# A change to a kernel

A Trainium2 kernel in raw Bass. Each change is traced through the code before it is run; then its result is given, and at the end why.

## The inputs

The reference program's inputs, by name, type and shape:

~~~text
L0_attn_x: float32 [1, 4096, 256]
L0_attn_w_q: float32 [256, 256]
L0_attn_w_k: float32 [256, 256]
L0_attn_w_v: float32 [256, 256]
L0_attn_w_o: float32 [256, 256]
L0_ffn_w_gate: float32 [704, 256]
L0_ffn_w_up: float32 [704, 256]
L0_ffn_w_down: float32 [256, 704]
~~~

## The kernel

This version passes the check below. Parts that the changes do not touch are left out, as marked.

~~~python
from contextlib import ExitStack
import concourse.bass as bass
from concourse import mybir
F32 = mybir.dt.float32
BF16 = mybir.dt.bfloat16
U32 = mybir.dt.uint32
ALU = mybir.AluOpType
ACT = mybir.ActivationFunctionType
AX = mybir.AxisListType
P = 128
TOK = 4096
E = 256
KE = E // P
NT = TOK // P
HEADS = 16
HD = E // HEADS
INNER = 704
BLOCK = 16
XB = E // BLOCK
HB = INNER // BLOCK
HALF = INNER // 2
WG = 88
NG = INNER // WG
KI = 6
LAST = INNER - 5 * P
EPS = 1e-5
NP = 3
Q_RUNS = [(0, 0, 3), (3, 0, 2), (5, 0, 1)]
K_RUNS = [(0, 0, 1), (1, 0, 1), (2, 0, 1), (3, 1, 1), (4, 1, 1), (5, 2, 1)]
ROWS = HD * 6
SHIFT = 2
QB = 512
NQB = TOK // QB
QT = QB // P
KT = TOK // P
UNITS = HEADS * NQB
VW = 32
EXPONENT = 0x7F800000
MAGIC = 1.5 * 2.0 ** 22
NUDGE = 1.0 - 2.0 ** -22
def wait(engine, sem, value):
    if not isinstance(value, int) or value > 0:
        engine.wait_ge(sem, value)
def blocks(ap):
    return ap.rearrange("p (b k) -> p b k", k=BLOCK)
class Quant:
    STEPS = 7
    def __init__(self, src, n, amax, scale, inv, t, e, codes, step, done, base):
        self.src, self.n, self.amax, self.scale, self.inv = src, n, amax, scale, inv
        self.t, self.e, self.codes, self.step, self.done, self.base = t, e, codes, step, done, base
    def spread(self, ap):
        return ap.unsqueeze(2).to_broadcast([ap.shape[0], self.n, BLOCK])
def quantise(v, *quants):
    for k in range(Quant.STEPS + 1):
        for q in quants:
            if k:
                v.wait_ge(q.step, q.base + k)
            if k == 0:
                ins = v.tensor_reduce(q.amax, blocks(q.src), AX.X, ALU.max, apply_absolute_value=True)
            elif k == 1:
                ins = v.tensor_scalar(q.scale, q.amax, 1.0 / 6.0, 1e-12, ALU.mult, ALU.max)
            elif k == 2:
                ins = v.reciprocal(q.inv, q.scale)
            elif k == 3:
                ins = v.scalar_tensor_tensor(blocks(q.t), blocks(q.src), NUDGE, q.spread(q.inv),
                                             ALU.mult, ALU.mult)
            elif k == 4:
                ins = v.tensor_scalar(q.e.bitcast(U32), q.t.bitcast(U32), EXPONENT, None, ALU.bitwise_and)
            elif k == 5:
                ins = v.tensor_scalar(q.e, q.e, 1.0, MAGIC, ALU.max, ALU.mult)
            elif k == 6:
                ins = v.tensor_tensor(q.t, q.t, q.e, ALU.add)
            else:
                ins = v.tensor_tensor(q.codes, q.t, q.e, ALU.subtract)
            ins.then_inc(q.step if k < Quant.STEPS else q.done, 1)
class Layout:
    pass
def memory(nc, ctx):
    m = Layout()
    def sb(name, shape, dt=F32):
        return ctx.enter_context(nc.sbuf_tensor(name, shape, dt))
    m.x = sb("x", [P, NT, E])
    m.ident = sb("ident", [P, P])
    m.w_gu = sb("w_gu", [P, KE, 2 * INNER])
    m.w_dn = sb("w_dn", [P, KI, E])
    m.v = sb("v", [P, KT, HEADS, HD])
    m.y = sb("y", [P, UNITS, QT, HD])
    m.stats = sb("stats", [P, NT, 6])
    m.mean = sb("mean", [P, NT, 2])
    m.rstd = sb("rstd", [P, NT])
    return m
def prepare(nc, m, w_gate, w_up, w_down, x_in, ident_in):
    with ExitStack() as ctx:
        def sb(name, shape, dt=F32):
            return ctx.enter_context(nc.sbuf_tensor(name, shape, dt))
        wg = sb("wp_g", [WG, NG, E])
        wu = sb("wp_u", [WG, NG, E])
        wd = sb("wp_d", [P, KE, INNER])
        nb = NG * XB
        amax = sb("wp_amax", [P, nb])
        inv = sb("wp_inv", [P, nb])
        scale = [sb(f"wp_scale{i}", [P, nb]) for i in range(3)]
        t = sb("wp_t", [P, NG * E])
        e = sb("wp_e", [P, NG * E])
        r = sb("wp_r", [P, NG * E])
        ps = ctx.enter_context(nc.psum_tensor("wp_ps", [P, 4, 4 * P], F32))
        s_load = [ctx.enter_context(nc.semaphore(f"wp_load{i}")) for i in range(4)]
        s_x = ctx.enter_context(nc.semaphore("wp_x"))
        s_step = ctx.enter_context(nc.semaphore("wp_step"))
        s_code = ctx.enter_context(nc.semaphore("wp_code"))
        s_quant = ctx.enter_context(nc.semaphore("wp_quant"))
        s_turn = ctx.enter_context(nc.semaphore("wp_turn"))
        s_copy = ctx.enter_context(nc.semaphore("wp_copy"))
        block = ctx.enter_context(nc.Block())
        mats = [(wg, WG, NG * XB), (wu, WG, NG * XB), (wd, P, KE * HB)]
        turns = []
        for g in range(NG):
            for k in range(KE):
                turns.append((0, wg[:, g, k * P:(k + 1) * P], WG, P, m.w_gu[:, k, g * WG:(g + 1) * WG]))
        for g in range(NG):
            for k in range(KE):
                turns.append((1, wu[:, g, k * P:(k + 1) * P], WG, P,
                              m.w_gu[:, k, INNER + g * WG:INNER + (g + 1) * WG]))
        for c in range(KI):
            n = P if c < KI - 1 else LAST
            for o in range(KE):
                turns.append((2, wd[:, o, c * P:c * P + n], P, n, m.w_dn[0:n, c, o * P:(o + 1) * P]))
        @block.sync
        def _(sp):
            sp.dma_start(wg[:], w_gate.rearrange("(g p) k -> p g k", p=WG)).then_inc(s_load[0], 16)
            sp.dma_start(wu[:], w_up.rearrange("(g p) k -> p g k", p=WG)).then_inc(s_load[1], 16)
            sp.dma_start(wd[:], w_down.rearrange("(g p) k -> p g k", p=P)).then_inc(s_load[2], 16)
            sp.dma_start(m.ident[:], ident_in).then_inc(s_load[3], 16)
            sp.dma_start(m.x[:], x_in.rearrange("(t p) k -> p t k", p=P)).then_inc(s_x, 16)
        @block.vector
        def _(v):
            for i, (w, rows, n) in enumerate(mats):
                v.wait_ge(s_load[i], 16)
                if i:
                    v.wait_ge(s_quant, i)
                quantise(v, Quant(w[:].rearrange("p g k -> p (g k)"), n, amax[0:rows, 0:n],
                                  scale[i][0:rows, 0:n], inv[0:rows, 0:n], t[0:rows, 0:n * BLOCK],
                                  e[0:rows, 0:n * BLOCK], r[0:rows, 0:n * BLOCK], s_step, s_code,
                                  Quant.STEPS * i))
            v.wait_ge(s_x, 16)
            for n in range(NT):
                v.bn_stats(m.stats[:, n, :], m.x[:, n, :])
        @block.gpsimd
        def _(g):
            for i, (w, rows, n) in enumerate(mats):
                g.wait_ge(s_code, i + 1)
                g.tensor_tensor(blocks(w[:].rearrange("p g k -> p (g k)")), blocks(r[0:rows, 0:n * BLOCK]),
                                scale[i][0:rows, 0:n].unsqueeze(2).to_broadcast([rows, n, BLOCK]),
                                ALU.mult).then_inc(s_quant, 1)
        @block.tensor
        def _(pe):
            pe.wait_ge(s_load[3], 16)
            for n, (i, src, rows, cols, _) in enumerate(turns):
                pe.wait_ge(s_quant, i + 1)
                if n >= 4:
                    pe.wait_ge(s_copy, n - 3)
                pe.transpose(ps[0:cols, n % 4, 0:rows], src, m.ident[0:rows, 0:rows]).then_inc(s_turn, 1)
        @block.scalar
        def _(a):
            for n, (_, _, rows, cols, dst) in enumerate(turns):
                a.wait_ge(s_turn, n + 1)
                a.copy(dst, ps[0:cols, n % 4, 0:rows]).then_inc(s_copy, 1)
def layernorm_stats(nc, m, name):
    with ExitStack() as ctx:
        root = ctx.enter_context(nc.sbuf_tensor(name + "_root", [P, NT], F32))
        s_step = ctx.enter_context(nc.semaphore(name + "_step"))
        s_var = ctx.enter_context(nc.semaphore(name + "_var"))
        s_root = ctx.enter_context(nc.semaphore(name + "_root"))
        block = ctx.enter_context(nc.Block())
        @block.vector
        def _(v):
            for t in range(NT):
                v.bn_aggr(m.mean[:, t, :], m.stats[:, t, :]).then_inc(s_step, 1)
            v.wait_ge(s_step, NT)
            v.tensor_scalar(root[:], m.mean[:, :, 1], EPS, None, ALU.add).then_inc(s_var, 1)
            v.wait_ge(s_root, 1)
            v.reciprocal(m.rstd[:], root[:]).then_inc(s_step, 1)
        @block.scalar
        def _(a):
            a.wait_ge(s_var, 1)
            a.activation(root[:], root[:], ACT.Sqrt).then_inc(s_root, 1)
def ffn(nc, m, name, out=None):
    with ExitStack() as ctx:
        def sb(n, shape, dt=F32):
            return ctx.enter_context(nc.sbuf_tensor(f"{name}_{n}", shape, dt))
        def sem(n):
            return ctx.enter_context(nc.semaphore(f"{name}_{n}"))
        xn = sb("xn", [P, E])
        x_t, x_e, x_r, x_q = (sb(n, [P, E]) for n in ("x_t", "x_e", "x_r", "x_q"))
        x_amax, x_inv = sb("x_amax", [P, XB]), sb("x_inv", [P, XB])
        x_scale = sb("x_scale", [P, XB])
# ... lines 197 to 199 left out
        h_t, h_e, h_r, h_q = (sb(n, [P, INNER]) for n in ("h_t", "h_e", "h_r", "h_q"))
        h_amax, h_inv = sb("h_amax", [P, HB]), sb("h_inv", [P, HB])
        h_scale = sb("h_scale", [P, HB])
        h_turned = sb("h_turned", [P, KI, P])
        ps_x = ctx.enter_context(nc.psum_tensor(name + "_ps_x", [P, 512], F32))
        ps_gu = ctx.enter_context(nc.psum_tensor(name + "_ps_gu", [P, 4, 512], F32))
        ps_h = ctx.enter_context(nc.psum_tensor(name + "_ps_h", [P, 2, 512], F32))
        ps_d = ctx.enter_context(nc.psum_tensor(name + "_ps_d", [P, 512], F32))
        s_x_step, s_h_step, s_xn = sem("x_step"), sem("h_step"), sem("xn")
        s_x_codes, s_x_quant, s_x_turn, s_x_copy = (sem("x_" + n) for n in ("codes", "quant", "turn", "copy"))
        s_gate, s_up, s_silu, s_h = sem("gate"), sem("up"), sem("silu"), sem("h")
        s_h_codes, s_h_quant, s_h_turn, s_h_copy = (sem("h_" + n) for n in ("codes", "quant", "turn", "copy"))
        s_down, s_added, s_out = sem("down"), sem("added"), sem("out")
        block = ctx.enter_context(nc.Block())
        gate = ps_gu[:, 0:2, 0:HALF]
        up = ps_gu[:, 2:4, 0:HALF]
        @block.vector
        def _(v):
            def normalise(i):
                v.tensor_scalar(xn[:], m.x[:, i, :], m.mean[:, i, 0:1], m.rstd[:, bass.ds(i, 1)],
                                ALU.subtract, ALU.mult).then_inc(s_xn, 1)
            def x_codes(i):
                v.wait_ge(s_xn, i + 1)
                wait(v, s_x_quant, i)
                return Quant(xn[:], XB, x_amax[:], x_scale[:], x_inv[:], x_t[:], x_e[:], x_r[:],
                             s_x_step, s_x_codes, Quant.STEPS * i)
            def hidden(i):
                v.wait_ge(s_silu, i + 1)
                v.wait_ge(s_up, i + 1)
                v.tensor_tensor(h[:].rearrange("p (a b) -> p a b", a=2), up,
                                silu[:].rearrange("p (a b) -> p a b", a=2), ALU.mult).then_inc(s_h, 1)
            def h_codes(i):
                v.wait_ge(s_h, i + 1)
                wait(v, s_h_quant, i)
                return Quant(h[:], HB, h_amax[:], h_scale[:], h_inv[:], h_t[:], h_e[:], h_r[:],
                             s_h_step, s_h_codes, Quant.STEPS * i)
            def add(i):
                v.wait_ge(s_down, i + 1)
                v.scalar_tensor_tensor(m.x[:, i, :], ps_d[:, 0:E], 0.5, m.x[:, i, :],
                                       ALU.mult, ALU.add).then_inc(s_added, 1)
                if out is None:
                    v.wait_ge(s_added, i + 1)
                    v.bn_stats(m.stats[:, i, :], m.x[:, i, :])
            for i in range(2):
                normalise(i)
                quantise(v, x_codes(i))
            normalise(2)
            hidden(0)
            quantise(v, h_codes(0), x_codes(2))
            normalise(3)
            hidden(1)
            quantise(v, h_codes(1), x_codes(3))
            normalise(4)
            with v.Fori(2, NT - 3) as i:
                hidden(i)
                quantise(v, h_codes(i), x_codes(i + 2))
                add(i - 2)
                normalise(i + 3)
            for i in range(NT - 3, NT):
                hidden(i)
                if i == NT - 3:
                    quantise(v, h_codes(i), x_codes(i + 2))
                else:
                    quantise(v, h_codes(i))
                add(i - 2)
            add(NT - 2)
            add(NT - 1)
        @block.gpsimd
        def _(g):
            def scaled(dst, codes, scale, n):
                return g.tensor_tensor(blocks(dst), blocks(codes),
                                       scale.unsqueeze(2).to_broadcast([P, n, BLOCK]), ALU.mult)
            def x_quant(i):
                g.wait_ge(s_x_codes, i + 1)
                wait(g, s_x_turn, i)
                scaled(x_q[:], x_r[:], x_scale[:], XB).then_inc(s_x_quant, 1)
            def h_quant(i):
                g.wait_ge(s_h_codes, i + 1)
                wait(g, s_h_turn, i)
                scaled(h_q[:], h_r[:], h_scale[:], HB).then_inc(s_h_quant, 1)
            x_quant(0)
            x_quant(1)
            h_quant(0)
            x_quant(2)
            with g.Fori(1, NT - 2) as i:
                h_quant(i)
                x_quant(i + 2)
            h_quant(NT - 2)
            h_quant(NT - 1)
        @block.tensor
        def _(pe):
            def turn_x(i):
                pe.wait_ge(s_x_quant, i + 1)
                wait(pe, s_x_copy, i)
                for k in range(KE):
                    mm = pe.transpose(ps_x[:, k * P:(k + 1) * P], x_q[:, k * P:(k + 1) * P], m.ident[:])
                mm.then_inc(s_x_turn, 1)
# ... lines 297 to 372 left out
        if out is not None:
            @block.sync
            def _(sp):
                with sp.Fori(0, NT) as i:
                    sp.wait_ge(s_added, i + 1)
                    sp.dma_start(out[i, :, :], m.x[:, i, :]).then_inc(s_out, 16)
                sp.wait_ge(s_out, 16 * NT)
def project(nc, m, wqkv, cos_in, sin_in, q_parts, k_parts):
    with ExitStack() as ctx:
        def sb(n, shape, dt=F32):
            return ctx.enter_context(nc.sbuf_tensor("pj_" + n, shape, dt))
        def sem(n):
            return ctx.enter_context(nc.semaphore("pj_" + n))
        G = E // P
        J = 2 * G
        w = sb("w", [P, KE, 3 * E])
        xn = sb("xn", [P, QT, E])
        x_turned = sb("x_turned", [P, QT, KE, P])
        cos, sin = sb("cos", [P, NT, HD]), sb("sin", [P, NT, HD])
        straight, crossed, rot = (sb(n, [P, 2, 2 * E]) for n in ("straight", "crossed", "rot"))
        rest = sb("rest", [P, J, QB])
        parts = sb("parts", [P, J, NP, QB], BF16)
        ps_x = ctx.enter_context(nc.psum_tensor("pj_ps_x", [P, 512], F32))
        ps_v = ctx.enter_context(nc.psum_tensor("pj_ps_v", [P, 512], F32))
        ps_qk = ctx.enter_context(nc.psum_tensor("pj_ps_qk", [P, 2, 2 * E], F32))
        ps_job = ctx.enter_context(nc.psum_tensor("pj_ps_job", [P, J, QB], F32))
        s_load, s_norm, s_turn, s_copy, s_qkv, s_vcopy = (
            sem(n) for n in ("load", "norm", "turn", "copy", "qkv", "vcopy"))
        s_prod, s_rot, s_rturn, s_p0, s_rest, s_p1, s_p2 = (
            sem(n) for n in ("prod", "rot", "rturn", "p0", "rest", "p1", "p2"))
        s_put = [sem(f"put{j}") for j in range(J)]
        block = ctx.enter_context(nc.Block())
        def heads(ap):
            return ap.rearrange("p (h d) -> p h d", d=HD)
        def pairs(ap, which):
            return ap.rearrange("p (h i two) -> p h i two", two=2, i=HD // 2)[:, :, :, which]
        @block.sync
        def _(sp):
            sp.dma_start(w[:], wqkv.rearrange("(k p) n -> p k n", p=P)).then_inc(s_load, 16)
            sp.dma_start(cos[:], cos_in).then_inc(s_load, 16)
            sp.dma_start(sin[:], sin_in).then_inc(s_load, 16)
            with sp.Fori(0, NQB) as c:
                for j in range(J):
                    sp.wait_ge(s_p2, J * c + j + 1)
                    dst = (q_parts, k_parts)[j // G]
                    sp.dma_start(dst[c, j % G], parts[:, j, :, :]).then_inc(s_put[j], 16)
            for j in range(J):
                sp.wait_ge(s_put[j], 16 * NQB)
        @block.tensor
        def _(pe):
            def turn_x(n, t):
                pe.wait_ge(s_norm, n + 1)
                wait(pe, s_copy, n)
                for k in range(KE):
                    mm = pe.transpose(ps_x[:, k * P:(k + 1) * P], xn[:, t, k * P:(k + 1) * P], m.ident[:])
                mm.then_inc(s_turn, 1)
# ... lines 429 to 439 left out
            def turn_rot(n, t, c):
                pe.wait_ge(s_rot, n + 1)
                if t == 0:
                    wait(pe, s_rest, J * c)
                for j in range(J):
                    mm = pe.transpose(ps_job[:, j, t * P:(t + 1) * P], rot[:, t % 2, j * P:(j + 1) * P],
                                      m.ident[:])
                mm.then_inc(s_rturn, 1)
            def chunk(c, first=False, last=False):
                for t in range(QT):
                    n = QT * c + t
                    qkv(n, t)
                    if not (last and t == QT - 1):
                        turn_x(n + 1, (t + 1) % QT)
                    if not (first and t == 0):
                        turn_rot(n - 1, (t - 1) % QT, c if t else c - 1)
            pe.wait_ge(s_load, 48)
            turn_x(0, 0)
            chunk(0, first=True)
            with pe.Fori(1, NQB - 1) as c:
# ... lines 460 to 463 left out
        def _(v):
            def normalise(n, t):
                wait(v, s_turn, n - QT + 1)
                v.tensor_scalar(xn[:, t, :], m.x[:, n, :], m.mean[:, n, 0:1], m.rstd[:, bass.ds(n, 1)],
                                ALU.subtract, ALU.mult).then_inc(s_norm, 1)
# ... lines 469 to 484 left out
            def chunk(c, first=False, last=False):
                for t in range(QT):
                    n = QT * c + t
                    if not (last and t >= QT - 2):
                        normalise(n + 2, (t + 2) % QT)
                    rotate(n, t)
                    if t == 0 and not first:
                        rests(c - 1)
            v.wait_ge(s_load, 48)
            for n in range(2):
                normalise(n, n)
            chunk(0, first=True)
# ... lines 497 to 501 left out
        def _(g):
            def add(n, t):
                b = t % 2
                g.wait_ge(s_prod, n + 1)
                wait(g, s_rturn, n - 1)
                g.tensor_tensor(rot[:, b, :], straight[:, b, :], crossed[:, b, :], ALU.add).then_inc(s_rot, 1)
            def third(c, j):
                g.wait_ge(s_p1, J * c + j + 1)
                g.tensor_tensor(parts[:, j, 2, :], rest[:, j, :], parts[:, j, 1, :],
                                ALU.subtract).then_inc(s_p2, 1)
            def chunk(c, first=False):
                for t in range(QT):
                    add(QT * c + t, t)
                    if not first:
                        if t in (1, 2):
                            third(c - 1, 2 * t - 2)
                            third(c - 1, 2 * t - 1)
            chunk(0, first=True)
            with g.Fori(1, NQB) as c:
                chunk(c)
            for j in range(J):
                third(NQB - 1, j)
# ... lines 524 to 540 left out
            def chunk(c, first=False, last=False):
                for t in range(QT):
                    n = QT * c + t
                    if not (last and t == QT - 1):
                        copy_x(n + 1, (t + 1) % QT)
                    copy_v(n)
                    if not first:
                        if t == 0:
                            for j in range(J):
                                first_part(c - 1, j)
                        elif t < 3:
                            second_part(c - 1, 2 * t - 2)
                            second_part(c - 1, 2 * t - 1)
# ... lines 554 to 562 left out
def attend(nc, m, q_parts, k_parts):
    with ExitStack() as ctx:
        def sb(n, shape, dt=F32):
            return ctx.enter_context(nc.sbuf_tensor("at_" + n, shape, dt))
        def sem(n):
            return ctx.enter_context(nc.semaphore("at_" + n))
        keys = sb("keys", [P, 2, TOK], BF16)
# ... lines 570 to 575 left out
        shift = sb("shift", [P, 32], BF16)
# ... lines 577 to 579 left out
        inv = sb("inv", [P, QT])
        warm = sb("warm", [P, 1])
        ps_max = ctx.enter_context(nc.psum_tensor("at_ps_max", [P, 2, 1024], F32))
        ps_exp = ctx.enter_context(nc.psum_tensor("at_ps_exp", [P, 3, 512], F32))
        ps_sum = ctx.enter_context(nc.psum_tensor("at_ps_sum", [P, 512], F32))
        s_init = sem("init")
# ... lines 586 to 595 left out
        s_vh, s_vh_one = sem("vh"), sem("vh_one")
        block = ctx.enter_context(nc.Block())
        Q_LOADS = 16 * len(Q_RUNS)
        Q_EXP_LOADS = Q_LOADS + 16 * 4
        K_LOADS = 16 * len(K_RUNS)
        PAIRS = 16
        GROUPS = KT // 4
        EXP_BANK = (0, 1, 0, 2)
        TURN = 4
        COPY = PAIRS - 3
# ... lines 606 to 609 left out
        def sum_slot(slot):
            return (slot + TURN) % 2
# ... lines 612 to 654 left out
                step(HEADS - 1, j, 1, last=True)
        @block.gpsimd
        def _(g):
            g.memset(keys[ROWS:P, :, :], 1.0).then_inc(s_init, 1)
            g.wait_ge(s_init, 1)
            g.memset(shift[:], 0.0).then_inc(s_init, 1)
            g.memset(sums[:], 0.0).then_inc(s_sums, 1)
            for slot in range(2):
                g.memset(vh[:, slot, :, HD:HD + 1], 1.0).then_inc(s_vh_one, 1)
                g.memset(vh[:, slot, :, HD + 1:VW], 0.0).then_inc(s_vh_one, 1)
            for slot in range(2):
                g.tensor_copy(vh[:, slot, :, 0:HD], m.v[:, :, slot, :]).then_inc(s_vh, 1)
            def split(u):
                g.wait_ge(s_neg, 2 * u + 2)
# ... lines 669 to 686 left out
        def _(pe):
# ... lines 688 to 755 left out
                else:
                    weigh(u, GROUPS - 1, k)
                    finish(u, sum_slot(1 - r), PAIRS * UNITS)
            pe.wait_ge(s_init, 2)
            pe.wait_ge(s_vh_one, 4)
            pe.wait_ge(s_keys[0], K_LOADS)
            for u in range(2):
                pe.wait_ge(s_q_max[u], Q_LOADS)
                for n in range(2 * PAIRS):
                    score(u, n, u, 0)
            begin(0, 0, 0, 0)
            def head(h, k, half, last=False):
                with pe.Fori(0, NQB // 2 - 1) as j:
                    for r in range(2):
# ... lines 770 to 783 left out
        def _(a):
            a.activation(warm[:], m.ident[:, 0:1], ACT.Exp).then_inc(s_exp, 2)
            def unit(u):
                for t in range(KT):
                    a.wait_ge(s_shifted, KT * u + t + 1)
                    if t % 4 == 0:
                        wait(a, s_weighted, GROUPS * u + t // 4 - 1)
                    a.activation(probs[:, t % 8, :], ps_exp[:, EXP_BANK[t % 4], :], ACT.Exp, scale=0.25).then_inc(s_exp, 1)
            unit(0)
            with a.Fori(1, UNITS) as u:
                unit(u)
        @block.vector
        def _(v):
            v.memset(inv[:], 0.0).then_inc(s_total, 2)
            def transposed_shift(u, slot, before):
                v.wait_ge(s_parts, u + 1)
                wait(v, s_q_exp[slot], Q_EXP_LOADS * before)
                v.transpose(shift_t[:, slot, :], shift[:]).then_inc(s_shift, 1)
            def copy_sums(u):
                v.wait_ge(s_weighted, GROUPS * (u + 1))
# ... lines 804 to 811 left out
            def invert(u):
                v.wait_ge(s_total, u + 3)
                v.reciprocal(inv[:], total[:, :, HD]).then_inc(s_inv, 1)
            def divide(u):
                v.wait_ge(s_inv, u + 1)
                v.tensor_tensor(m.y[:, u, :, :], total[:, :, 0:HD],
                                inv[:].unsqueeze(2).to_broadcast([P, QT, HD]), ALU.mult).then_inc(s_y, 1)
# ... lines 819 to 854 left out
                add_groups(u, sum_slot(slot))
                invert(u)
                divide(u)
def add_attention(nc, m, wo):
    with ExitStack() as ctx:
        def sb(n, shape, dt=F32):
            return ctx.enter_context(nc.sbuf_tensor("wo_" + n, shape, dt))
        def sem(n):
            return ctx.enter_context(nc.semaphore("wo_" + n))
        w = sb("w", [P, KE, E])
        tile = sb("tile", [P, QT, HEADS, HD])
        turned = sb("turned", [P, QT, KE * P])
        ps_t = ctx.enter_context(nc.psum_tensor("wo_ps_t", [P, QT, 512], F32))
        ps_o = ctx.enter_context(nc.psum_tensor("wo_ps_o", [P, QT, 512], F32))
        s_w, s_tile, s_turn, s_copy, s_out, s_add = (sem(n) for n in ("w", "tile", "turn", "copy", "out", "add"))
        block = ctx.enter_context(nc.Block())
        y = m.y[:].rearrange("p (h c) i d -> p h c i d", c=NQB)
        @block.sync
        def _(sp):
            sp.dma_start(w[:], wo.rearrange("(k p) n -> p k n", p=P)).then_inc(s_w, 16)
        @block.tensor
        def _(pe):
            def chunk(c):
                for i in range(QT):
                    n = QT * c + i
                    pe.wait_ge(s_tile, n + 1)
                    wait(pe, s_copy, n - QT + 1)
                    for k in range(KE):
                        mm = pe.transpose(ps_t[:, i, k * P:(k + 1) * P],
                                          tile[:, i, :, :].rearrange("p h d -> p (h d)")[:, k * P:(k + 1) * P],
                                          m.ident[:])
                    mm.then_inc(s_turn, 1)
                for i in range(QT):
                    n = QT * c + i
                    pe.wait_ge(s_copy, n + 1)
                    wait(pe, s_add, n - QT + 1)
                    for k in range(KE):
                        mm = pe.matmul(ps_o[:, i, 0:E], turned[:, i, k * P:(k + 1) * P], w[:, k, :],
                                       start=(k == 0), stop=(k == KE - 1))
                    mm.then_inc(s_out, 1)
            pe.wait_ge(s_w, 16)
            chunk(0)
            with pe.Fori(1, NQB) as c:
                chunk(c)
        @block.scalar
        def _(a):
            def chunk(c):
                for i in range(QT):
                    n = QT * c + i
                    a.wait_ge(s_turn, n + 1)
                    wait(a, s_out, n - QT + 1)
                    a.copy(turned[:, i, :], ps_t[:, i, 0:E]).then_inc(s_copy, 1)
            chunk(0)
            with a.Fori(1, NQB) as c:
                chunk(c)
        @block.gpsimd
        def _(g):
            def chunk(c):
                for i in range(QT):
                    n = QT * c + i
                    wait(g, s_turn, n - QT + 1)
                    g.tensor_copy(tile[:, i, :, :], y[:, :, c, i, :]).then_inc(s_tile, 1)
            chunk(0)
            with g.Fori(1, NQB) as c:
                chunk(c)
        @block.vector
        def _(v):
            def chunk(c):
                for i in range(QT):
                    n = QT * c + i
                    v.wait_ge(s_out, n + 1)
                    v.tensor_tensor(m.x[:, n, :], ps_o[:, i, 0:E], m.x[:, n, :], ALU.add).then_inc(s_add, 1)
                    v.wait_ge(s_add, n + 1)
                    v.bn_stats(m.stats[:, n, :], m.x[:, n, :])
            with v.Fori(0, NQB) as c:
                chunk(c)
def macaron(nc, x, w_gate, w_up, w_down, wqkv, wo, cos, sin, ident, out):
    q_parts = nc.dram_tensor("q_parts", [NP, E, TOK], BF16).ap()
    k_parts = nc.dram_tensor("k_parts", [NP, E, TOK], BF16).ap()
    with ExitStack() as ctx:
        m = memory(nc, ctx)
        prepare(nc, m, w_gate, w_up, w_down, x, ident)
        layernorm_stats(nc, m, "ln1")
        ffn(nc, m, "ffn1")
        layernorm_stats(nc, m, "ln2")
        project(nc, m, wqkv, cos, sin, *(a.rearrange("n (g d) (c q) -> c g d n q", d=P, q=QB)
                                         for a in (q_parts, k_parts)))
        attend(nc, m, q_parts.rearrange("n (h d) (c q) -> h c n d q", d=HD, q=QB),
               k_parts.rearrange("n (h d) q -> h n d q", d=HD))
        add_attention(nc, m, wo)
        layernorm_stats(nc, m, "ln3")
        ffn(nc, m, "ffn2", out.rearrange("(t p) k -> t p k", p=P))
def kernel(**inputs):
# ... lines 948 to 950 left out
    def w(name):
        return np.asarray(inputs["L0_" + name])
    angles = np.power(np.float32(10000.0), np.float32(2.0) * np.arange(HD // 2, dtype=np.float32) / np.float32(HD))
    theta = np.arange(TOK, dtype=np.float32)[:, None] * angles[None, :]
    cos = np.repeat(np.cos(theta), 2, axis=1).reshape(NT, P, HD).transpose(1, 0, 2)
    sin = np.concatenate([-np.sin(theta), np.sin(theta)], axis=1).reshape(NT, P, HD).transpose(1, 0, 2)
    arrays = {
        "x": w("attn_x").reshape(TOK, E),
        "w_gate": w("ffn_w_gate"), "w_up": w("ffn_w_up"), "w_down": w("ffn_w_down"),
        "wqkv": np.concatenate([w("attn_w_q").T, w("attn_w_k").T, w("attn_w_v").T], axis=1),
        "wo": w("attn_w_o").T,
        "cos": cos, "sin": sin, "ident": np.eye(P, dtype=np.float32),
# ... lines 963 to 965 left out
    args = {n: nc.dram_tensor("in_" + n, a.shape, mybir.dt.from_np(a.dtype), kind="ExternalInput").ap()
            for n, a in arrays.items()}
    out = nc.dram_tensor("out", (TOK, E), F32, kind="ExternalOutput").ap()
    macaron(nc, out=out, **args)
# ... lines 970 to 972 left out
~~~

## The check

Each version is built for the chip and then run in the instruction-level simulator with its race detector on. The run must end, and the outputs must be finite and agree with the reference within bounds. A version can fail by a data race, a semaphore race, a deadlock, NaN or inf, wrong values, a read of memory that it has not written, or a refusal by the build. The simulator fills memory that was never written with NaN and refuses most reads of bytes that still belong to an earlier tile. The race detector takes semaphore waits and drains, with what follows from them, as order. Queue order serves between TensorE's matmuls and transposes, except in the row-tile case below; on another engine it does not order a compute instruction's write after an earlier compute instruction's read, whatever the distance. It also counts as data races, when nothing orders them, two engines on one PSUM bank and 32-partition quadrant, reads included; two matmuls from different row tiles of one tiling mode into one bank and quadrant; and two Pool instructions in which different Q7 cores both read or both write the same 16 partitions, the cores being counted from each operand's start partition. A wait on an engine's compute instruction covers its earlier compute instructions. Most reads of SBUF or PSUM bytes last written under another tensor's name are refused, padding included.

## Change 1, to the kernel above

~~~diff
--- before.py
+++ after.py
@@ -19,8 +19,6 @@
 XB = E // BLOCK
 HB = INNER // BLOCK
 HALF = INNER // 2
-WG = 88
-NG = INNER // WG
 KI = 6
 LAST = INNER - 5 * P
 EPS = 1e-5
@@ -45,19 +43,21 @@
     return ap.rearrange("p (b k) -> p b k", k=BLOCK)
 class Quant:
     STEPS = 7
-    def __init__(self, src, n, amax, scale, inv, t, e, codes, step, done, base):
+    def __init__(self, src, n, amax, scale, inv, t, e, step, base, sem_free=None, free=0):
         self.src, self.n, self.amax, self.scale, self.inv = src, n, amax, scale, inv
-        self.t, self.e, self.codes, self.step, self.done, self.base = t, e, codes, step, done, base
+        self.t, self.e, self.step, self.base = t, e, step, base
+        self.sem_free, self.free = sem_free, free
     def spread(self, ap):
         return ap.unsqueeze(2).to_broadcast([ap.shape[0], self.n, BLOCK])
 def quantise(v, *quants):
-    for k in range(Quant.STEPS + 1):
+    for k in range(Quant.STEPS):
         for q in quants:
             if k:
                 v.wait_ge(q.step, q.base + k)
             if k == 0:
                 ins = v.tensor_reduce(q.amax, blocks(q.src), AX.X, ALU.max, apply_absolute_value=True)
             elif k == 1:
+                wait(v, q.sem_free, q.free)
                 ins = v.tensor_scalar(q.scale, q.amax, 1.0 / 6.0, 1e-12, ALU.mult, ALU.max)
             elif k == 2:
                 ins = v.reciprocal(q.inv, q.scale)
@@ -68,11 +68,14 @@
                 ins = v.tensor_scalar(q.e.bitcast(U32), q.t.bitcast(U32), EXPONENT, None, ALU.bitwise_and)
             elif k == 5:
                 ins = v.tensor_scalar(q.e, q.e, 1.0, MAGIC, ALU.max, ALU.mult)
-            elif k == 6:
+            else:
                 ins = v.tensor_tensor(q.t, q.t, q.e, ALU.add)
-            else:
-                ins = v.tensor_tensor(q.codes, q.t, q.e, ALU.subtract)
-            ins.then_inc(q.step if k < Quant.STEPS else q.done, 1)
+            ins.then_inc(q.step, 1)
+def scaled_codes(g, dst, codes, q, code_sem, code_count, done):
+    g.wait_ge(q.step, q.base + Quant.STEPS)
+    g.tensor_tensor(codes, q.t, q.e, ALU.subtract).then_inc(code_sem, 1)
+    g.wait_ge(code_sem, code_count)
+    g.tensor_tensor(blocks(dst), blocks(codes), q.spread(q.scale), ALU.mult).then_inc(done, 1)
 class Layout:
     pass
 def memory(nc, ctx):
@@ -84,87 +87,105 @@
     m.w_gu = sb("w_gu", [P, KE, 2 * INNER])
     m.w_dn = sb("w_dn", [P, KI, E])
     m.v = sb("v", [P, KT, HEADS, HD])
+    m.w_qkv = sb("w_qkv", [P, KE, 3 * E])
+    m.w_o = sb("w_o", [P, KE, E])
+    m.cos, m.sin = sb("cos", [P, NT, HD]), sb("sin", [P, NT, HD])
     m.y = sb("y", [P, UNITS, QT, HD])
     m.stats = sb("stats", [P, NT, 6])
     m.mean = sb("mean", [P, NT, 2])
     m.rstd = sb("rstd", [P, NT])
     return m
-def prepare(nc, m, w_gate, w_up, w_down, x_in, ident_in):
+def prepare(nc, m, w_gu, w_down, x_in, ident_in, wqkv, cos_in, sin_in, wo):
     with ExitStack() as ctx:
         def sb(name, shape, dt=F32):
             return ctx.enter_context(nc.sbuf_tensor(name, shape, dt))
-        wg = sb("wp_g", [WG, NG, E])
-        wu = sb("wp_u", [WG, NG, E])
-        wd = sb("wp_d", [P, KE, INNER])
-        nb = NG * XB
-        amax = sb("wp_amax", [P, nb])
-        inv = sb("wp_inv", [P, nb])
-        scale = [sb(f"wp_scale{i}", [P, nb]) for i in range(3)]
-        t = sb("wp_t", [P, NG * E])
-        e = sb("wp_e", [P, NG * E])
-        r = sb("wp_r", [P, NG * E])
+        GU = 2 * INNER // P
+        gu = sb("wp_gu", [P, GU, E])
+        dn = sb("wp_dn", [P, KE, INNER])
+        gu_t, gu_e, gu_codes = (sb("wp_gu_" + n, [P, GU, E]) for n in ("t", "e", "codes"))
+        dn_t, dn_e, dn_codes = (sb("wp_dn_" + n, [P, KE, INNER]) for n in ("t", "e", "codes"))
+        gu_amax, gu_scale, gu_inv = (sb("wp_gu_" + n, [P, GU, XB]) for n in ("amax", "scale", "inv"))
+        dn_amax, dn_scale, dn_inv = (sb("wp_dn_" + n, [P, KE, HB]) for n in ("amax", "scale", "inv"))
         ps = ctx.enter_context(nc.psum_tensor("wp_ps", [P, 4, 4 * P], F32))
-        s_load = [ctx.enter_context(nc.semaphore(f"wp_load{i}")) for i in range(4)]
-        s_x = ctx.enter_context(nc.semaphore("wp_x"))
-        s_step = ctx.enter_context(nc.semaphore("wp_step"))
+        CUTS = [(0, 4), (4, 8), (8, GU)]
+        PIECES = len(CUTS) + 1
+        s_load = [ctx.enter_context(nc.semaphore(f"wp_load{i}")) for i in range(PIECES)]
+        s_step = [ctx.enter_context(nc.semaphore(f"wp_step{i}")) for i in range(PIECES)]
+        XC = 4
+        s_x = [ctx.enter_context(nc.semaphore(f"wp_x{i}")) for i in range(XC)]
+        s_ident = ctx.enter_context(nc.semaphore("wp_ident"))
+        s_later = ctx.enter_context(nc.semaphore("wp_later"))
         s_code = ctx.enter_context(nc.semaphore("wp_code"))
         s_quant = ctx.enter_context(nc.semaphore("wp_quant"))
         s_turn = ctx.enter_context(nc.semaphore("wp_turn"))
         s_copy = ctx.enter_context(nc.semaphore("wp_copy"))
         block = ctx.enter_context(nc.Block())
-        mats = [(wg, WG, NG * XB), (wu, WG, NG * XB), (wd, P, KE * HB)]
-        turns = []
-        for g in range(NG):
+        def flat(ap):
+            return ap.rearrange("p g k -> p (g k)")
+        def part(i, gu_buffer, dn_buffer):
+            return flat(gu_buffer[:, CUTS[i][0]:CUTS[i][1], :] if i < len(CUTS) else dn_buffer[:])
+        def quantisation(i):
+            w = part(i, gu, dn)
+            return Quant(w, w.shape[1] // BLOCK, part(i, gu_amax, dn_amax), part(i, gu_scale, dn_scale),
+                         part(i, gu_inv, dn_inv), part(i, gu_t, dn_t), part(i, gu_e, dn_e), s_step[i], 0)
+        banks = []
+        for i, (lo, hi) in enumerate(CUTS):
             for k in range(KE):
-                turns.append((0, wg[:, g, k * P:(k + 1) * P], WG, P, m.w_gu[:, k, g * WG:(g + 1) * WG]))
-        for g in range(NG):
-            for k in range(KE):
-                turns.append((1, wu[:, g, k * P:(k + 1) * P], WG, P,
-                              m.w_gu[:, k, INNER + g * WG:INNER + (g + 1) * WG]))
-        for c in range(KI):
+                banks.append((i, [(gu[:, g, k * P:(k + 1) * P], P) for g in range(lo, hi)],
+                              m.w_gu[:, k, lo * P:hi * P]))
+        for c in range(0, KI - 2, 2):
+            banks.append((PIECES - 1, [(dn[:, o, d * P:(d + 1) * P], P) for d in (c, c + 1) for o in range(KE)],
+                          m.w_dn[:, c:c + 2, :].rearrange("p c n -> p (c n)")))
+        for c in range(KI - 2, KI):
             n = P if c < KI - 1 else LAST
-            for o in range(KE):
-                turns.append((2, wd[:, o, c * P:c * P + n], P, n, m.w_dn[0:n, c, o * P:(o + 1) * P]))
+            banks.append((PIECES - 1, [(dn[:, o, c * P:c * P + n], n) for o in range(KE)],
+                          m.w_dn[0:n, c, :]))
         @block.sync
         def _(sp):
-            sp.dma_start(wg[:], w_gate.rearrange("(g p) k -> p g k", p=WG)).then_inc(s_load[0], 16)
-            sp.dma_start(wu[:], w_up.rearrange("(g p) k -> p g k", p=WG)).then_inc(s_load[1], 16)
-            sp.dma_start(wd[:], w_down.rearrange("(g p) k -> p g k", p=P)).then_inc(s_load[2], 16)
-            sp.dma_start(m.ident[:], ident_in).then_inc(s_load[3], 16)
-            sp.dma_start(m.x[:], x_in.rearrange("(t p) k -> p t k", p=P)).then_inc(s_x, 16)
+            rows = w_gu.rearrange("(g p) k -> p g k", p=P)
+            for i, (lo, hi) in enumerate(CUTS):
+                sp.dma_start(gu[:, lo:hi, :], rows[:, lo:hi, :]).then_inc(s_load[i], 16)
+            sp.dma_start(dn[:], w_down.rearrange("(g p) k -> p g k", p=P)).then_inc(s_load[-1], 16)
+            sp.dma_start(m.ident[:], ident_in).then_inc(s_ident, 16)
+            tiles = x_in.rearrange("(t p) k -> p t k", p=P)
+            for i in range(XC):
+                lo, hi = NT // XC * i, NT // XC * (i + 1)
+                sp.dma_start(m.x[:, lo:hi, :], tiles[:, lo:hi, :]).then_inc(s_x[i], 16)
+            sp.dma_start(m.w_qkv[:], wqkv.rearrange("(k p) n -> p k n", p=P)).then_inc(s_later, 16)
+            sp.dma_start(m.w_o[:], wo.rearrange("(k p) n -> p k n", p=P)).then_inc(s_later, 16)
+            sp.dma_start(m.cos[:], cos_in).then_inc(s_later, 16)
+            sp.dma_start(m.sin[:], sin_in).then_inc(s_later, 16)
+            sp.wait_ge(s_later, 64)
         @block.vector
         def _(v):
-            for i, (w, rows, n) in enumerate(mats):
+            for i in range(0, PIECES, 2):
                 v.wait_ge(s_load[i], 16)
-                if i:
-                    v.wait_ge(s_quant, i)
-                quantise(v, Quant(w[:].rearrange("p g k -> p (g k)"), n, amax[0:rows, 0:n],
-                                  scale[i][0:rows, 0:n], inv[0:rows, 0:n], t[0:rows, 0:n * BLOCK],
-                                  e[0:rows, 0:n * BLOCK], r[0:rows, 0:n * BLOCK], s_step, s_code,
-                                  Quant.STEPS * i))
-            v.wait_ge(s_x, 16)
+                v.wait_ge(s_load[i + 1], 16)
+                quantise(v, quantisation(i), quantisation(i + 1))
             for n in range(NT):
+                if n % (NT // XC) == 0:
+                    v.wait_ge(s_x[n // (NT // XC)], 16)
                 v.bn_stats(m.stats[:, n, :], m.x[:, n, :])
         @block.gpsimd
         def _(g):
-            for i, (w, rows, n) in enumerate(mats):
-                g.wait_ge(s_code, i + 1)
-                g.tensor_tensor(blocks(w[:].rearrange("p g k -> p (g k)")), blocks(r[0:rows, 0:n * BLOCK]),
-                                scale[i][0:rows, 0:n].unsqueeze(2).to_broadcast([rows, n, BLOCK]),
-                                ALU.mult).then_inc(s_quant, 1)
+            for i in range(PIECES):
+                scaled_codes(g, part(i, gu, dn), part(i, gu_codes, dn_codes), quantisation(i),
+                             s_code, i + 1, s_quant)
         @block.tensor
         def _(pe):
-            pe.wait_ge(s_load[3], 16)
-            for n, (i, src, rows, cols, _) in enumerate(turns):
+            pe.wait_ge(s_ident, 16)
+            for n, (i, sources, _) in enumerate(banks):
                 pe.wait_ge(s_quant, i + 1)
                 if n >= 4:
                     pe.wait_ge(s_copy, n - 3)
-                pe.transpose(ps[0:cols, n % 4, 0:rows], src, m.ident[0:rows, 0:rows]).then_inc(s_turn, 1)
+                for j, (src, rows) in enumerate(sources):
+                    mm = pe.transpose(ps[0:rows, n % 4, j * P:(j + 1) * P], src, m.ident[:])
+                mm.then_inc(s_turn, 1)
         @block.scalar
         def _(a):
-            for n, (_, _, rows, cols, dst) in enumerate(turns):
+            for n, (_, sources, dst) in enumerate(banks):
                 a.wait_ge(s_turn, n + 1)
-                a.copy(dst, ps[0:cols, n % 4, 0:rows]).then_inc(s_copy, 1)
+                a.copy(dst, ps[0:sources[0][1], n % 4, 0:len(sources) * P]).then_inc(s_copy, 1)
 def layernorm_stats(nc, m, name):
     with ExitStack() as ctx:
         root = ctx.enter_context(nc.sbuf_tensor(name + "_root", [P, NT], F32))
@@ -213,6 +234,12 @@
         block = ctx.enter_context(nc.Block())
         gate = ps_gu[:, 0:2, 0:HALF]
         up = ps_gu[:, 2:4, 0:HALF]
+        def x_quantisation(i):
+            return Quant(xn[:], XB, x_amax[:], x_scale[:], x_inv[:], x_t[:], x_e[:],
+                         s_x_step, Quant.STEPS * i, s_x_quant, i)
+        def h_quantisation(i):
+            return Quant(h[:], HB, h_amax[:], h_scale[:], h_inv[:], h_t[:], h_e[:],
+                         s_h_step, Quant.STEPS * i, s_h_quant, i)
         @block.vector
         def _(v):
             def normalise(i):
@@ -220,9 +247,7 @@
                                 ALU.subtract, ALU.mult).then_inc(s_xn, 1)
             def x_codes(i):
                 v.wait_ge(s_xn, i + 1)
-                wait(v, s_x_quant, i)
-                return Quant(xn[:], XB, x_amax[:], x_scale[:], x_inv[:], x_t[:], x_e[:], x_r[:],
-                             s_x_step, s_x_codes, Quant.STEPS * i)
+                return x_quantisation(i)
             def hidden(i):
                 v.wait_ge(s_silu, i + 1)
                 v.wait_ge(s_up, i + 1)
@@ -230,9 +255,7 @@
                                 silu[:].rearrange("p (a b) -> p a b", a=2), ALU.mult).then_inc(s_h, 1)
             def h_codes(i):
                 v.wait_ge(s_h, i + 1)
-                wait(v, s_h_quant, i)
-                return Quant(h[:], HB, h_amax[:], h_scale[:], h_inv[:], h_t[:], h_e[:], h_r[:],
-                             s_h_step, s_h_codes, Quant.STEPS * i)
+                return h_quantisation(i)
             def add(i):
                 v.wait_ge(s_down, i + 1)
                 v.scalar_tensor_tensor(m.x[:, i, :], ps_d[:, 0:E], 0.5, m.x[:, i, :],
@@ -245,20 +268,20 @@
                 quantise(v, x_codes(i))
             normalise(2)
             hidden(0)
-            quantise(v, h_codes(0), x_codes(2))
+            quantise(v, x_codes(2), h_codes(0))
             normalise(3)
             hidden(1)
-            quantise(v, h_codes(1), x_codes(3))
+            quantise(v, x_codes(3), h_codes(1))
             normalise(4)
             with v.Fori(2, NT - 3) as i:
                 hidden(i)
-                quantise(v, h_codes(i), x_codes(i + 2))
+                quantise(v, x_codes(i + 2), h_codes(i))
                 add(i - 2)
                 normalise(i + 3)
             for i in range(NT - 3, NT):
                 hidden(i)
                 if i == NT - 3:
-                    quantise(v, h_codes(i), x_codes(i + 2))
+                    quantise(v, x_codes(i + 2), h_codes(i))
                 else:
                     quantise(v, h_codes(i))
                 add(i - 2)
@@ -266,24 +289,17 @@
             add(NT - 1)
         @block.gpsimd
         def _(g):
-            def scaled(dst, codes, scale, n):
-                return g.tensor_tensor(blocks(dst), blocks(codes),
-                                       scale.unsqueeze(2).to_broadcast([P, n, BLOCK]), ALU.mult)
             def x_quant(i):
-                g.wait_ge(s_x_codes, i + 1)
                 wait(g, s_x_turn, i)
-                scaled(x_q[:], x_r[:], x_scale[:], XB).then_inc(s_x_quant, 1)
+                scaled_codes(g, x_q[:], x_r[:], x_quantisation(i), s_x_codes, i + 1, s_x_quant)
             def h_quant(i):
-                g.wait_ge(s_h_codes, i + 1)
                 wait(g, s_h_turn, i)
-                scaled(h_q[:], h_r[:], h_scale[:], HB).then_inc(s_h_quant, 1)
+                scaled_codes(g, h_q[:], h_r[:], h_quantisation(i), s_h_codes, i + 1, s_h_quant)
             x_quant(0)
             x_quant(1)
-            h_quant(0)
-            x_quant(2)
-            with g.Fori(1, NT - 2) as i:
-                h_quant(i)
-                x_quant(i + 2)
+            with g.Fori(2, NT) as i:
+                x_quant(i)
+                h_quant(i - 2)
             h_quant(NT - 2)
             h_quant(NT - 1)
         @block.tensor
@@ -377,7 +393,7 @@
                     sp.wait_ge(s_added, i + 1)
                     sp.dma_start(out[i, :, :], m.x[:, i, :]).then_inc(s_out, 16)
                 sp.wait_ge(s_out, 16 * NT)
-def project(nc, m, wqkv, cos_in, sin_in, q_parts, k_parts):
+def project(nc, m, q_parts, k_parts):
     with ExitStack() as ctx:
         def sb(n, shape, dt=F32):
             return ctx.enter_context(nc.sbuf_tensor("pj_" + n, shape, dt))
@@ -385,10 +401,9 @@
             return ctx.enter_context(nc.semaphore("pj_" + n))
         G = E // P
         J = 2 * G
-        w = sb("w", [P, KE, 3 * E])
+        w, cos, sin = m.w_qkv, m.cos, m.sin
         xn = sb("xn", [P, QT, E])
         x_turned = sb("x_turned", [P, QT, KE, P])
-        cos, sin = sb("cos", [P, NT, HD]), sb("sin", [P, NT, HD])
         straight, crossed, rot = (sb(n, [P, 2, 2 * E]) for n in ("straight", "crossed", "rot"))
         rest = sb("rest", [P, J, QB])
         parts = sb("parts", [P, J, NP, QB], BF16)
@@ -396,8 +411,8 @@
         ps_v = ctx.enter_context(nc.psum_tensor("pj_ps_v", [P, 512], F32))
         ps_qk = ctx.enter_context(nc.psum_tensor("pj_ps_qk", [P, 2, 2 * E], F32))
         ps_job = ctx.enter_context(nc.psum_tensor("pj_ps_job", [P, J, QB], F32))
-        s_load, s_norm, s_turn, s_copy, s_qkv, s_vcopy = (
-            sem(n) for n in ("load", "norm", "turn", "copy", "qkv", "vcopy"))
+        s_norm, s_turn, s_copy, s_qkv, s_vcopy = (
+            sem(n) for n in ("norm", "turn", "copy", "qkv", "vcopy"))
         s_prod, s_rot, s_rturn, s_p0, s_rest, s_p1, s_p2 = (
             sem(n) for n in ("prod", "rot", "rturn", "p0", "rest", "p1", "p2"))
         s_put = [sem(f"put{j}") for j in range(J)]
@@ -408,9 +423,6 @@
             return ap.rearrange("p (h i two) -> p h i two", two=2, i=HD // 2)[:, :, :, which]
         @block.sync
         def _(sp):
-            sp.dma_start(w[:], wqkv.rearrange("(k p) n -> p k n", p=P)).then_inc(s_load, 16)
-            sp.dma_start(cos[:], cos_in).then_inc(s_load, 16)
-            sp.dma_start(sin[:], sin_in).then_inc(s_load, 16)
             with sp.Fori(0, NQB) as c:
                 for j in range(J):
                     sp.wait_ge(s_p2, J * c + j + 1)
@@ -453,7 +465,6 @@
                         turn_x(n + 1, (t + 1) % QT)
                     if not (first and t == 0):
                         turn_rot(n - 1, (t - 1) % QT, c if t else c - 1)
-            pe.wait_ge(s_load, 48)
             turn_x(0, 0)
             chunk(0, first=True)
             with pe.Fori(1, NQB - 1) as c:
@@ -490,7 +501,6 @@
                     rotate(n, t)
                     if t == 0 and not first:
                         rests(c - 1)
-            v.wait_ge(s_load, 48)
             for n in range(2):
                 normalise(n, n)
             chunk(0, first=True)
@@ -655,9 +665,6 @@
                 step(HEADS - 1, j, 1, last=True)
         @block.gpsimd
         def _(g):
-            g.memset(keys[ROWS:P, :, :], 1.0).then_inc(s_init, 1)
-            g.wait_ge(s_init, 1)
-            g.memset(shift[:], 0.0).then_inc(s_init, 1)
             g.memset(sums[:], 0.0).then_inc(s_sums, 1)
             for slot in range(2):
                 g.memset(vh[:, slot, :, HD:HD + 1], 1.0).then_inc(s_vh_one, 1)
@@ -756,13 +763,13 @@
                 else:
                     weigh(u, GROUPS - 1, k)
                     finish(u, sum_slot(1 - r), PAIRS * UNITS)
-            pe.wait_ge(s_init, 2)
-            pe.wait_ge(s_vh_one, 4)
             pe.wait_ge(s_keys[0], K_LOADS)
             for u in range(2):
                 pe.wait_ge(s_q_max[u], Q_LOADS)
                 for n in range(2 * PAIRS):
                     score(u, n, u, 0)
+            pe.wait_ge(s_init, 2)
+            pe.wait_ge(s_vh_one, 4)
             begin(0, 0, 0, 0)
             def head(h, k, half, last=False):
                 with pe.Fori(0, NQB // 2 - 1) as j:
@@ -795,6 +802,9 @@
         @block.vector
         def _(v):
             v.memset(inv[:], 0.0).then_inc(s_total, 2)
+            v.memset(shift[:], 0.0).then_inc(s_init, 1)
+            v.memset(keys[ROWS:P, :, :], 1.0).then_inc(s_init, 1)
+            v.wait_ge(s_init, 2)
             def transposed_shift(u, slot, before):
                 v.wait_ge(s_parts, u + 1)
                 wait(v, s_q_exp[slot], Q_EXP_LOADS * before)
@@ -855,23 +865,20 @@
                 add_groups(u, sum_slot(slot))
                 invert(u)
                 divide(u)
-def add_attention(nc, m, wo):
+def add_attention(nc, m):
     with ExitStack() as ctx:
         def sb(n, shape, dt=F32):
             return ctx.enter_context(nc.sbuf_tensor("wo_" + n, shape, dt))
         def sem(n):
             return ctx.enter_context(nc.semaphore("wo_" + n))
-        w = sb("w", [P, KE, E])
+        w = m.w_o
         tile = sb("tile", [P, QT, HEADS, HD])
         turned = sb("turned", [P, QT, KE * P])
         ps_t = ctx.enter_context(nc.psum_tensor("wo_ps_t", [P, QT, 512], F32))
         ps_o = ctx.enter_context(nc.psum_tensor("wo_ps_o", [P, QT, 512], F32))
-        s_w, s_tile, s_turn, s_copy, s_out, s_add = (sem(n) for n in ("w", "tile", "turn", "copy", "out", "add"))
+        s_tile, s_turn, s_copy, s_out, s_add = (sem(n) for n in ("tile", "turn", "copy", "out", "add"))
         block = ctx.enter_context(nc.Block())
         y = m.y[:].rearrange("p (h c) i d -> p h c i d", c=NQB)
-        @block.sync
-        def _(sp):
-            sp.dma_start(w[:], wo.rearrange("(k p) n -> p k n", p=P)).then_inc(s_w, 16)
         @block.tensor
         def _(pe):
             def chunk(c):
@@ -892,7 +899,6 @@
                         mm = pe.matmul(ps_o[:, i, 0:E], turned[:, i, k * P:(k + 1) * P], w[:, k, :],
                                        start=(k == 0), stop=(k == KE - 1))
                     mm.then_inc(s_out, 1)
-            pe.wait_ge(s_w, 16)
             chunk(0)
             with pe.Fori(1, NQB) as c:
                 chunk(c)
@@ -928,20 +934,20 @@
                     v.bn_stats(m.stats[:, n, :], m.x[:, n, :])
             with v.Fori(0, NQB) as c:
                 chunk(c)
-def macaron(nc, x, w_gate, w_up, w_down, wqkv, wo, cos, sin, ident, out):
+def macaron(nc, x, w_gu, w_down, wqkv, wo, cos, sin, ident, out):
     q_parts = nc.dram_tensor("q_parts", [NP, E, TOK], BF16).ap()
     k_parts = nc.dram_tensor("k_parts", [NP, E, TOK], BF16).ap()
     with ExitStack() as ctx:
         m = memory(nc, ctx)
-        prepare(nc, m, w_gate, w_up, w_down, x, ident)
+        prepare(nc, m, w_gu, w_down, x, ident, wqkv, cos, sin, wo)
         layernorm_stats(nc, m, "ln1")
         ffn(nc, m, "ffn1")
         layernorm_stats(nc, m, "ln2")
-        project(nc, m, wqkv, cos, sin, *(a.rearrange("n (g d) (c q) -> c g d n q", d=P, q=QB)
+        project(nc, m, *(a.rearrange("n (g d) (c q) -> c g d n q", d=P, q=QB)
                                          for a in (q_parts, k_parts)))
         attend(nc, m, q_parts.rearrange("n (h d) (c q) -> h c n d q", d=HD, q=QB),
                k_parts.rearrange("n (h d) q -> h n d q", d=HD))
-        add_attention(nc, m, wo)
+        add_attention(nc, m)
         layernorm_stats(nc, m, "ln3")
         ffn(nc, m, "ffn2", out.rearrange("(t p) k -> t p k", p=P))
 def kernel(**inputs):
@@ -956,7 +962,7 @@
     sin = np.concatenate([-np.sin(theta), np.sin(theta)], axis=1).reshape(NT, P, HD).transpose(1, 0, 2)
     arrays = {
         "x": w("attn_x").reshape(TOK, E),
-        "w_gate": w("ffn_w_gate"), "w_up": w("ffn_w_up"), "w_down": w("ffn_w_down"),
+        "w_gu": np.concatenate([w("ffn_w_gate"), w("ffn_w_up")]), "w_down": w("ffn_w_down"),
         "wqkv": np.concatenate([w("attn_w_q").T, w("attn_w_k").T, w("attn_w_v").T], axis=1),
         "wo": w("attn_w_o").T,
         "cos": cos, "sin": sin, "ident": np.eye(P, dtype=np.float32),
~~~

### Trace

1. The diff, in order.
- Constants: `WG` and `NG` go.
- `Quant`/`quantise`: `codes` and `done` go. Seven vector steps remain, with a new wait on `sem_free` at k == 1. `scaled_codes` puts the subtract and the multiply on gpsimd.
- `memory`: adds `w_qkv`, `w_o`, `cos`, `sin`.
- `prepare`: gate and up become one `gu` of 11 row groups in three cuts plus `dn`. Up to four transposes go into a bank, `x` loads in four pieces, and the later weights load here.
- `ffn`: the quantise order is x then h, and gpsimd runs x(i) then h(i-2).
- `project` and `add_attention`: their loads and load waits go.
- `attend`: the memsets of `keys[ROWS:P]` and `shift` move to vector, and two PE waits move below the first scores.
- `macaron`/`kernel`: `w_gu` is the concatenation.

2. Step counts of `quantise`. Before, k = 0..6 raised `step` and k = 7 raised `done`. Now k = 0..6 all raise `step`, so it is still 7 per tile and base `Quant.STEPS * i` holds. For tile 0, gpsimd waits for 7. For tile 1, vector k = 1 waits for 8, which needs the k = 6 increment of tile 0 as well as the new k = 0. All increments come from vector alone. The count is consistent.

3. Can vector overwrite `t`, `e` or `scale` while gpsimd still reads them? `scaled_codes` reads `q.t` and `q.e`, then `q.scale`, and its multiply raises `done`, which is `s_x_quant` or `s_h_quant`. The next tile writes `scale` at k = 1, `inv` at 2, `t` at 3 and `e` at 4. Before k = 1 stands `wait(v, q.sem_free, q.free)`, with `s_x_quant, i`. For tile 5 it needs 5, so the multiply of tile 4 is complete, and its subtract completed earlier through `g.wait_ge(code_sem, code_count)`. Only `amax` is written before that wait (k = 0). Its one reader is vector's own k = 1, which the k = 2 wait of the previous tile covered. Closed by the wait at k == 1.

4. `x_r` is now written by gpsimd and read by gpsimd. Is subtract(i) ordered after multiply(i-1) has read `x_r`? Queue order does not serve there. Subtract(i) waits for `step` >= 7i+7, which includes k = 1 of tile i, which waited for `s_x_quant` >= i, raised by multiply(i-1). The chain closes it. The multiply's read of `codes` after the subtract has its own wait. The Trainium skill (GPSIMD Engine Reference) warns that consecutive Pool instructions are no barrier between cores. Here every operand starts at partition 0 and a wait lies between as well.

5. Overwriting `xn` and `h`. `normalise(i+1)` follows quantise of the earlier tile. The last reader of `xn` is k = 3, and vector waited for base+4 before k = 4. The same holds for `hidden` and `h`. gpsimd reads neither. No overlap.

6. Can the new gpsimd order cycle? Order: x0, x1, then (x2,h0), (x3,h1), ..., (x31,h29), h30, h31. That is 32 of each, and `s_x_codes` and `s_h_codes` count in order. x_quant(2) waits for `s_x_turn` >= 2, which is turn_x(1), and h_quant(0) now stands behind it. A cycle needs PE to place turn_x(i+1) behind turn_h(i). Vector's `hidden(i)` waits for `s_up` i+1, so turn_x(i) is already done when x(i+2) is quantised. turn_x(i+1) then needs only `s_x_quant` >= i+2 (x0..x(i+1), issued earlier on gpsimd) and the copy of tile i. The PE loop order is left out. The two-tile x lookahead and `add(i - 2)` after `hidden(i)` fit a turn_x that runs ahead of turn_h, but the printed lines do not prove it.

7. Vector's waits in that loop, trip i = 2: x(4) at k = 1 needs `s_x_quant` >= 4, that is x3. On gpsimd x3 stands after h0 and needs turn_x(2), already done because `hidden(2)` passed. h(2) at k = 1 needs h1, just behind x3, which needs `s_h_turn` >= 1. In the tail, `quantise(v, h_codes(30))` needs h29, the last loop trip on gpsimd. Consistent. At the loop's first trip `wait(g, s_h_turn, i)` gets i-2, a runtime 0. A wait for >= 0 is met at once.

8. `prepare` quantisation. Cuts 4, 4, 3 row groups give widths 1024, 1024, 768; `dn` gives 1408. Block counts are 64, 64, 48, 88, matching 16 per row group in `gu_amax` and 44 in `dn_amax`. The slices cover adjacent groups, so flattening is contiguous. `s_step[i]` has base 0 and `free` 0, so `wait(v, None, 0)` does nothing. Every piece has its own buffers. Loads 0 to 3 are each waited for on their own semaphore.

9. Is the multiply into `gu` ordered after vector's reads of it? The reads are k = 0 and k = 3, and `s_step[i]` >= 7 covers both. Closed.

10. Bank turns. For cut 0, k = 0: four [128,128] transposes at columns 0, 128, 256, 384 fill 512 fp32, exactly one bank. The copy takes 512 columns to `m.w_gu[:, 0, 0:512]`. The third cut writes and copies 384, to columns 1024:1408. Gate rows 0..703 and up rows 704..1407 fall where the old layout had them. For `dn`, c = 0 and 2 order (d,o) as 00,01,10,11, matching "p (c n)". c = 4 has 256 columns; c = 5 has 64 rows into `m.w_dn[0:64, 5, :]`. Could a later transpose damage its neighbour in the bank? The skill's PSUM page says that a first matmul clears bits and not data, and nothing accumulates here. Bank reuse at n waits for `s_copy` >= n-3, the copy of n-4. `mm.then_inc` rides on the last transpose, and matmuls complete in program order.

11. Moved loads. `sp.wait_ge(s_later, 64)` waits for all four DMAs, full increments only, before the sync part of the prepare block ends. `s_x` pieces are 8 tiles each, waited for at n = 0, 8, 16, 24. `project` and `add_attention` then read `m.w_qkv`, `m.cos`, `m.sin` and `m.w_o` under the names that were written, two blocks or more later.

12. Space. Persistent: 3 x 32768 + 512 + 11264 + 6144 + 1152 + 12288 = 129664 bytes. `prepare` adds 4 x 11264 + 4 x 5632 + 2112 + 1056 = 70752. Together 200416, against about 212992 usable by the skill's SBUF page. `attend` grows by 12288; its total cannot be formed.

13. `attend`: does a first `score` read `keys[96:128]` before the ones are written? `score` is left out. `q_max` is awaited for `Q_LOADS` only, six row runs of 16, so 96 rows. The four further loads belong to `s_q_exp`, which carries the shift that the ones multiply. No printed memset fills other rows of a max query. So scores over rows 0 to 95 are what the printed lines support. `begin` follows `pe.wait_ge(s_init, 2)` and `pe.wait_ge(s_vh_one, 4)`.

14. `shift` is memset by vector and filled after `split` on gpsimd, which no longer has its own memset before it. `split(u)` waits for `s_neg`. The maxima lie in PSUM, which gpsimd cannot read. Vector's `v.wait_ge(s_init, 2)` precedes everything it does with them, so a negation derived from vector's maxima is ordered behind the memset. The negation itself is left out. Partition start 96 with 32 rows is a plain vector memset, and the key DMAs fill rows 0 to 95. The remaining gpsimd memsets start at partition 0, so the removed wait guarded only the removed pair.

15. Weighing. No printed line yields a fault. The riskiest new access is gpsimd's read of `t` and `e` beside vector's next tile, closed by `wait(v, q.sem_free, q.free)` at k == 1. Among what remains open are the PE order in `ffn` and the rows that `score` reads, both on left-out lines. The forecast is a pass.

Verdict before the run: it passes the check (chance of passing: 82 in 100).

### Result

The version passed the check.

## Why change 1 passed

A near version failed with a data race:

~~~text
RaceCondition: Single-core race (core 0)
WRITE(at_shift) without proper synchronization with prior op WRITE(at_shift) which is Pool instruction #207, but this WRITE is only synchronized with Pool instructions through #205.
Prior Instruction I-2372 :  PL Memset wait:S[at_init]>=1 out=[dt.bfloat16@at_shift_set:[[32, 128], [1, 32]]] mode=Const constant=0  update:S[at_init]++1
Current Instruction I-6908 : DVE TensorReduce out=[dt.bfloat16@at_shift_set:[[32, 128], [1, 4]]] in=[dt.float32@at_maxes_set:[[32, 128], [4, 4], [1, 4]]] op=AluOpType.max axis=AxisListType.X negate=True  update:S[at_neg]++1
~~~

From that version to this one:

~~~diff
--- before.py
+++ after.py
@@ -666,7 +666,4 @@
         @block.gpsimd
         def _(g):
-            g.memset(keys[ROWS:P, :, :], 1.0).then_inc(s_init, 1)
-            g.wait_ge(s_init, 1)
-            g.memset(shift[:], 0.0).then_inc(s_init, 1)
             g.memset(sums[:], 0.0).then_inc(s_sums, 1)
             for slot in range(2):
@@ -806,4 +803,7 @@
         def _(v):
             v.memset(inv[:], 0.0).then_inc(s_total, 2)
+            v.memset(shift[:], 0.0).then_inc(s_init, 1)
+            v.memset(keys[ROWS:P, :, :], 1.0).then_inc(s_init, 1)
+            v.wait_ge(s_init, 2)
             def transposed_shift(u, slot, before):
                 v.wait_ge(s_parts, u + 1)
~~~

The easiest place to break was `shift`. Before the change, Pool zeroed it under `s_init`, and `pe.wait_ge(s_init, 2)` stood ahead of the first `score` calls. Vector's later work on those scores was therefore likely ordered after the memset through TensorE. Change 1 moves that PE wait below the first scores, so that path no longer covers the first maxima.

The near version kept the memset on Pool. Its message names the pair: the Pool Memset I-2372 of `at_shift`, and the DVE TensorReduce I-6908, with `negate=True`, which writes four columns of `at_shift` and raises `at_neg`. The memset is Pool instruction #207, but the reduce was ordered with Pool only through #205. The two writes were unordered.

The passing version removes Pool's `g.memset(shift[:], 0.0)` and puts `v.memset(shift[:], 0.0)` and the `keys` memset on vector. They are followed by `v.wait_ge(s_init, 2)`, which both increments must meet. Every later vector write of `shift` then follows a completed memset. TensorE still has `pe.wait_ge(s_init, 2)` before `begin`.

The rule comes from the message and the check: two writes to the same bytes on different engines need a semaphore path between them.

The trace in hindsight. The forecast was right. Step 14 decided it: it named `v.wait_ge(s_init, 2)` as the order for the negation, but it left out that the moved PE wait had been the likely earlier protection.

Step 14 is false in "filled after `split` on gpsimd": the message shows a DVE TensorReduce writing four columns of `at_shift` and raising `at_neg`, which `split` waits for, so vector's write comes before it. Its "The maxima lie in PSUM" is false too: the reduce reads `at_maxes`, which is none of the three PSUM tensors of `attend`, and those already fill all eight banks. Its "guarded only the removed pair" is too narrow: by the check's rule on Q7 cores the removed wait also stood between the Pool memset of `keys[ROWS:P]` and the `vh` memsets, a need that went with the `keys` memset. Step 13's "six row runs" are three loads in `Q_RUNS`, of 3, 2 and 1 groups of 16 rows; its 96 rows stand.

Recounted without change: 129664 + 70752 = 200416 bytes, block counts 64, 64, 48, 88, and 32 x and 32 h tiles on Pool.

Steps 6, 13 and 14 rested partly on left-out lines: the PE order in `ffn`, the rows `score` reads, and the negation. The pass settles the first two for the simulator; the near message shows the negation. A chip run: not run.

To carry over. When a consumer's wait on an initialisation semaphore moves below work that feeds another engine, find every engine that writes the initialised buffer and check that each still has its own path to the memset, as vector has here through `v.wait_ge(s_init, 2)`.
